# Moving the carry-state snapshot of the selective-scan loop from the scalar engine to GpSimd

A Trainium2 kernel in raw Bass, reviewed for correctness before it was run.

## The reference

~~~python
import numpy as np
import jax
import jax.numpy as jnp
def _softmax(x, axis=-1):
    return jax.nn.softmax(x, axis=axis)
def _gelu(x):
    return jax.nn.gelu(x, approximate=True)
def _silu(x):
    return jax.nn.silu(x)
def _sigmoid(x):
    return jax.nn.sigmoid(x)
def _layernorm(x, axis=-1, eps=1e-05):
    m = jnp.mean(x, axis=axis, keepdims=True)
    v = jnp.var(x, axis=axis, keepdims=True)
    return (x - m) / jnp.sqrt(v + eps)
def _scatter_add(tgt, idx, src, axis=0):
    return tgt.at[idx].add(src)
def _segment_sum(src, seg, n):
    return jax.ops.segment_sum(src, seg, n)
kernel_name = 'mk_conv_preact_d2_conv_nchw512_r2_0f2770'
def setup_inputs(seed: int=0):
    np.random.seed(seed)
    _w = jnp.asarray
    def _rec_inputs():
        import jax
        import jax.numpy as jnp
        _gk = jax.random.key(seed)
        x = -0.0002928 + 1 * jax.random.normal(jax.random.fold_in(_gk, 1), (2, 256, 32, 32), jnp.float32)
        return x
    x = _rec_inputs()
    def _L0_conv_setup():
        import jax, jax.numpy as jnp
        import numpy as np
        DIM, D_STATE, EXPAND, D_CONV = (256, 16, 2, 4)
        D_INNER = EXPAND * DIM
        DT_RANK = (DIM + 15) // 16
        EPS = 1e-05
        def _clamp(x):
            return jnp.clip(x, -10.0, 10.0)
        def _layernorm(x, w, b):
            mu = x.mean(-1, keepdims=True)
            var = x.var(-1, keepdims=True)
            return (x - mu) * jax.lax.rsqrt(var + EPS) * w + b
        key = jax.random.key(seed)
        ks = jax.random.split(key, 8)
        B, H, W = (2, 32, 32)
        def rn(k, shape, s=0.02):
            return jax.random.normal(k, shape, jnp.float32) * s
        return {'x': jax.random.normal(ks[0], (B, DIM, H, W), jnp.float32), 'norm_w': jnp.ones((DIM,), jnp.float32), 'norm_b': jnp.zeros((DIM,), jnp.float32), 'in_proj_w': rn(ks[1], (2 * D_INNER, DIM)), 'conv_w': rn(ks[2], (D_INNER, 1, D_CONV), 0.1), 'conv_b': jnp.zeros((D_INNER,), jnp.float32), 'x_proj_w': rn(ks[3], (DT_RANK + 2 * D_STATE, D_INNER)), 'dt_proj_w': rn(ks[4], (D_INNER, DT_RANK), 0.1), 'dt_proj_b': jnp.log(jnp.expm1(jnp.full((D_INNER,), 0.01, jnp.float32))), 'A_log': jnp.log(jnp.broadcast_to(jnp.arange(1, D_STATE + 1, dtype=jnp.float32), (D_INNER, D_STATE))), 'D': jnp.ones((D_INNER,), jnp.float32), 'out_proj_w': rn(ks[5], (DIM, D_INNER))}
    _L0_conv_all = _L0_conv_setup()
    _L0_conv_in = {k: v for k, v in _L0_conv_all.items() if k in ('norm_w', 'norm_b', 'in_proj_w', 'conv_w', 'conv_b', 'x_proj_w', 'dt_proj_w', 'dt_proj_b', 'A_log', 'D', 'out_proj_w')}
    del _L0_conv_all
    def _L1_conv_setup():
        import jax, jax.numpy as jnp
        import numpy as np
        DIM = 8
        HEADS = 32
        TOTAL = HEADS * DIM
        QKV_C = 3 * TOTAL
        PW_GROUPS = 3 * HEADS
        GSZ = QKV_C // PW_GROUPS
        EPS_ATT = 1e-15
        EPS_BN = 1e-05
        def _forward(x, qkv_w, dw_w, pw_w, proj_w, bn_gamma, bn_beta, bn_mean, bn_var):
            B, _, H, W = x.shape
            qkv = jnp.einsum('bchw,oc->bohw', x, qkv_w)
            agg = jax.lax.conv_general_dilated(qkv, dw_w, window_strides=(1, 1), padding=((2, 2), (2, 2)), feature_group_count=QKV_C, dimension_numbers=('NCHW', 'OIHW', 'NCHW'))
            agg = agg.reshape(B, PW_GROUPS, GSZ, H, W)
            agg = jnp.einsum('bgihw,goi->bgohw', agg, pw_w).reshape(B, QKV_C, H, W)
            qkv_cat = jnp.concatenate([qkv, agg], axis=1)
            N = H * W
            t = qkv_cat.reshape(B, -1, 3 * DIM, N)
            q = jax.nn.relu(t[:, :, :DIM])
            k = jax.nn.relu(t[:, :, DIM:2 * DIM])
            v = t[:, :, 2 * DIM:]
            v = jnp.concatenate([v, jnp.ones_like(v[:, :, :1])], axis=2)
            vk = jnp.einsum('bhdn,bhen->bhde', v, k)
            out = jnp.einsum('bhde,bhen->bhdn', vk, q)
            out = out[:, :, :-1] / (out[:, :, -1:] + EPS_ATT)
            out = out.reshape(B, -1, H, W)
            out = jnp.einsum('bchw,oc->bohw', out, proj_w)
            inv = bn_gamma / jnp.sqrt(bn_var + EPS_BN)
            out = out * inv[None, :, None, None] + (bn_beta - bn_mean * inv)[None, :, None, None]
            return out
        key = jax.random.key(seed)
        ks = jax.random.split(key, 10)
        B, C, H, W = (8, 256, 32, 32)
        OUT_C = 256
        x = jax.random.normal(ks[0], (B, C, H, W), dtype=jnp.float32)
        qkv_w = jax.random.normal(ks[1], (QKV_C, C), dtype=jnp.float32) * 0.02
        dw_w = jax.random.normal(ks[2], (QKV_C, 1, 5, 5), dtype=jnp.float32) * 0.05
        pw_w = jax.random.normal(ks[3], (PW_GROUPS, GSZ, GSZ), dtype=jnp.float32) * 0.1
        proj_w = jax.random.normal(ks[4], (OUT_C, 2 * TOTAL), dtype=jnp.float32) * 0.02
        bn_gamma = jnp.ones((OUT_C,), jnp.float32)
        bn_beta = jnp.zeros((OUT_C,), jnp.float32)
        bn_mean = jax.random.normal(ks[5], (OUT_C,), dtype=jnp.float32) * 0.01
        bn_var = jax.random.uniform(ks[6], (OUT_C,), minval=0.5, maxval=1.5, dtype=jnp.float32)
        return {'x': x, 'qkv_w': qkv_w, 'dw_w': dw_w, 'pw_w': pw_w, 'proj_w': proj_w, 'bn_gamma': bn_gamma, 'bn_beta': bn_beta, 'bn_mean': bn_mean, 'bn_var': bn_var}
    _L1_conv_all = _L1_conv_setup()
    _L1_conv_in = {k: v for k, v in _L1_conv_all.items() if k in ('qkv_w', 'dw_w', 'pw_w', 'proj_w', 'bn_gamma', 'bn_beta', 'bn_mean', 'bn_var')}
    del _L1_conv_all
    return {'x': x, 'L0_conv_norm_w': _L0_conv_in['norm_w'], 'L0_conv_norm_b': _L0_conv_in['norm_b'], 'L0_conv_in_proj_w': _L0_conv_in['in_proj_w'], 'L0_conv_conv_w': _L0_conv_in['conv_w'], 'L0_conv_conv_b': _L0_conv_in['conv_b'], 'L0_conv_x_proj_w': _L0_conv_in['x_proj_w'], 'L0_conv_dt_proj_w': _L0_conv_in['dt_proj_w'], 'L0_conv_dt_proj_b': _L0_conv_in['dt_proj_b'], 'L0_conv_A_log': _L0_conv_in['A_log'], 'L0_conv_D': _L0_conv_in['D'], 'L0_conv_out_proj_w': _L0_conv_in['out_proj_w'], 'L1_conv_qkv_w': _L1_conv_in['qkv_w'], 'L1_conv_dw_w': _L1_conv_in['dw_w'], 'L1_conv_pw_w': _L1_conv_in['pw_w'], 'L1_conv_proj_w': _L1_conv_in['proj_w'], 'L1_conv_bn_gamma': _L1_conv_in['bn_gamma'], 'L1_conv_bn_beta': _L1_conv_in['bn_beta'], 'L1_conv_bn_mean': _L1_conv_in['bn_mean'], 'L1_conv_bn_var': _L1_conv_in['bn_var']}
def reference(x, L0_conv_norm_w, L0_conv_norm_b, L0_conv_in_proj_w, L0_conv_conv_w, L0_conv_conv_b, L0_conv_x_proj_w, L0_conv_dt_proj_w, L0_conv_dt_proj_b, L0_conv_A_log, L0_conv_D, L0_conv_out_proj_w, L1_conv_qkv_w, L1_conv_dw_w, L1_conv_pw_w, L1_conv_proj_w, L1_conv_bn_gamma, L1_conv_bn_beta, L1_conv_bn_mean, L1_conv_bn_var):
    import jax
    import jax.numpy as jnp
    def _L0_conv_ref(x, norm_w, norm_b, in_proj_w, conv_w, conv_b, x_proj_w, dt_proj_w, dt_proj_b, A_log, D, out_proj_w):
        import jax, jax.numpy as jnp
        import numpy as np
        DIM, D_STATE, EXPAND, D_CONV = (256, 16, 2, 4)
        D_INNER = EXPAND * DIM
        DT_RANK = (DIM + 15) // 16
        EPS = 1e-05
        def _clamp(x):
            return jnp.clip(x, -10.0, 10.0)
        def _layernorm(x, w, b):
            mu = x.mean(-1, keepdims=True)
            var = x.var(-1, keepdims=True)
            return (x - mu) * jax.lax.rsqrt(var + EPS) * w + b
        B, C, H, W = x.shape
        L = H * W
        x = _clamp(x)
        xs = x.reshape(B, C, L).transpose(0, 2, 1)
        xs = _clamp(_layernorm(xs, norm_w, norm_b))
        xz = xs @ in_proj_w.T
        xin, z = jnp.split(xz, 2, axis=-1)
        xc = jax.lax.conv_general_dilated(xin.transpose(0, 2, 1), conv_w, (1,), [(D_CONV - 1, 0)], feature_group_count=D_INNER)
        xc = jax.nn.silu(xc + conv_b[None, :, None]).transpose(0, 2, 1)
        xdbl = xc @ x_proj_w.T
        dt = xdbl[..., :DT_RANK]
        Bm = xdbl[..., DT_RANK:DT_RANK + D_STATE]
        Cm = xdbl[..., DT_RANK + D_STATE:]
        dt = jax.nn.softplus(dt @ dt_proj_w.T + dt_proj_b)
        A = -jnp.exp(A_log)
        def step(h, inp):
            dt_t, B_t, C_t, x_t = inp
            dA = jnp.exp(dt_t[..., None] * A)
            h = dA * h + (dt_t * x_t)[..., None] * B_t[:, None, :]
            y = jnp.einsum('bdn,bn->bd', h, C_t)
            return (h, y)
        scan_xs = (dt.transpose(1, 0, 2), Bm.transpose(1, 0, 2), Cm.transpose(1, 0, 2), xc.transpose(1, 0, 2))
        h0 = jnp.zeros((B, D_INNER, D_STATE), xc.dtype)
        _, ys = jax.lax.scan(step, h0, scan_xs)
        y = ys.transpose(1, 0, 2) + xc * D
        y = y * jax.nn.silu(z)
        out = y @ out_proj_w.T
        out = _clamp(out)
        out = _layernorm(out, jnp.ones((C,), out.dtype), jnp.zeros((C,), out.dtype))
        out = out.transpose(0, 2, 1).reshape(B, C, H, W)
        return _clamp(out)
    def _L1_conv_ref(x, qkv_w, dw_w, pw_w, proj_w, bn_gamma, bn_beta, bn_mean, bn_var):
        import jax, jax.numpy as jnp
        import numpy as np
        DIM = 8
        HEADS = 32
        TOTAL = HEADS * DIM
        QKV_C = 3 * TOTAL
        PW_GROUPS = 3 * HEADS
        GSZ = QKV_C // PW_GROUPS
        EPS_ATT = 1e-15
        EPS_BN = 1e-05
        def _forward(x, qkv_w, dw_w, pw_w, proj_w, bn_gamma, bn_beta, bn_mean, bn_var):
            B, _, H, W = x.shape
            qkv = jnp.einsum('bchw,oc->bohw', x, qkv_w)
            agg = jax.lax.conv_general_dilated(qkv, dw_w, window_strides=(1, 1), padding=((2, 2), (2, 2)), feature_group_count=QKV_C, dimension_numbers=('NCHW', 'OIHW', 'NCHW'))
            agg = agg.reshape(B, PW_GROUPS, GSZ, H, W)
            agg = jnp.einsum('bgihw,goi->bgohw', agg, pw_w).reshape(B, QKV_C, H, W)
            qkv_cat = jnp.concatenate([qkv, agg], axis=1)
            N = H * W
            t = qkv_cat.reshape(B, -1, 3 * DIM, N)
            q = jax.nn.relu(t[:, :, :DIM])
            k = jax.nn.relu(t[:, :, DIM:2 * DIM])
            v = t[:, :, 2 * DIM:]
            v = jnp.concatenate([v, jnp.ones_like(v[:, :, :1])], axis=2)
            vk = jnp.einsum('bhdn,bhen->bhde', v, k)
            out = jnp.einsum('bhde,bhen->bhdn', vk, q)
            out = out[:, :, :-1] / (out[:, :, -1:] + EPS_ATT)
            out = out.reshape(B, -1, H, W)
            out = jnp.einsum('bchw,oc->bohw', out, proj_w)
            inv = bn_gamma / jnp.sqrt(bn_var + EPS_BN)
            out = out * inv[None, :, None, None] + (bn_beta - bn_mean * inv)[None, :, None, None]
            return out
        return _forward(x, qkv_w, dw_w, pw_w, proj_w, bn_gamma, bn_beta, bn_mean, bn_var)
    def _gn(v, G=32, eps=1e-05):
        B_, C_, H_, W_ = v.shape
        g = v.reshape(B_, G, C_ // G, H_, W_)
        m = jnp.mean(g, axis=(2, 3, 4), keepdims=True)
        s = jnp.var(g, axis=(2, 3, 4), keepdims=True)
        return ((g - m) / jnp.sqrt(s + eps)).reshape(v.shape)
    def _ln_c(v, eps=1e-06):
        m = jnp.mean(v, axis=1, keepdims=True)
        s = jnp.var(v, axis=1, keepdims=True)
        return (v - m) / jnp.sqrt(s + eps)
    def _ln_t(v, eps=1e-05):
        m = jnp.mean(v, axis=-1, keepdims=True)
        s = jnp.var(v, axis=-1, keepdims=True)
        return (v - m) / jnp.sqrt(s + eps)
    def _to_tokens(v):
        B_, C_, H_, W_ = v.shape
        return v.reshape(B_, C_, H_ * W_).transpose(0, 2, 1)
    def _from_tokens(t, like):
        B_, C_, H_, W_ = like.shape
        return t.transpose(0, 2, 1).reshape(B_, C_, H_, W_)
    x = x + _L0_conv_ref(_gn(x), L0_conv_norm_w, L0_conv_norm_b, L0_conv_in_proj_w, L0_conv_conv_w, L0_conv_conv_b, L0_conv_x_proj_w, L0_conv_dt_proj_w, L0_conv_dt_proj_b, L0_conv_A_log, L0_conv_D, L0_conv_out_proj_w)
    x = x + _L1_conv_ref(_gn(x), L1_conv_qkv_w, L1_conv_dw_w, L1_conv_pw_w, L1_conv_proj_w, L1_conv_bn_gamma, L1_conv_bn_beta, L1_conv_bn_mean, L1_conv_bn_var)
    return x
_drawn_inputs = setup_inputs
def setup_inputs(seed=0):
    import zlib
    import numpy as np
    out = dict(_drawn_inputs(seed))
    spreads = {'L0_conv_norm_w': (1.0, 0.2),
     'L0_conv_norm_b': (0.0, 0.1),
     'L0_conv_conv_b': (0.0, 0.1),
     'L0_conv_dt_proj_b': (-4.600166320800781, 0.6),
     'L0_conv_D': (1.0, 0.6),
     'L1_conv_bn_gamma': (1.0, 0.6),
     'L1_conv_bn_beta': (0.0, 0.1)}
    factors = {'L0_conv_x_proj_w': 28.817,
     'L0_conv_dt_proj_w': 60.778,
     'L0_conv_A_log': 31.373,
     'L1_conv_qkv_w': 5.535,
     'L1_conv_dw_w': 8.0,
     'L1_conv_pw_w': 8.0,
     'L1_conv_proj_w': 5.714,
     'L1_conv_bn_mean': 6.613,
     'L1_conv_bn_var': 8.0}
    for name, (base, spread) in spreads.items():
        noise = np.random.default_rng([zlib.crc32(name.encode()), seed]).standard_normal(out[name].shape)
        drawn = base * np.exp(spread * noise) if base else spread * noise
        out[name] = jnp.asarray(drawn.astype(out[name].dtype))
    for name, factor in factors.items():
        out[name] = (out[name] * factor).astype(out[name].dtype)
    return out
~~~

## The kernel before

This version passed the check below.

Parts that the change does not touch are left out, as marked.

~~~python
import itertools
from contextlib import ExitStack
import concourse.bass as bass
from concourse import mybir
ALU = mybir.AluOpType
ACT = mybir.ActivationFunctionType
F32 = mybir.dt.float32
BF16 = mybir.dt.bfloat16
P = 128
B = 2
C = 256
CT = C // P
HW = 32
L = HW * HW
HALF = 512
DI = 512
DT_ = DI // P
NS = 16
R = 16
XD = R + 2 * NS
KC = 4
OCT = P // NS
NG = B * DT_
BLOCKS = 2 * B
QN = 4
NQ = NS // QN
STEPS = BLOCKS * NQ * DT_
QC = 3 * C
QT = QC // P
HD = 8
PATCH_W = 4
EDGE = 2
AROWS = HW // 2 + EDGE
ACOLS = HW // PATCH_W + 1
AREA = AROWS * ACOLS
ROWBLOCKS = 3
GROUPS = P // HD
WINDOW = 44
BLK = L // P
UNITS = B * BLK // 2
ORDER = (2, 4, 3, 5, 1, 0)
CONVS = 5
PADW = HW + 4
TAPN = 25
MADE = ((0, 0), (1, 0), (5, 0), (0, 1), (1, 1), (2, 0), (2, 1), (3, 0), (3, 1), (5, 1), (4, 0), (4, 1))
CHUNKS = 4
LARGEST = 3e38
CLAMP = 10.0
LN_EXP = "natural_log_exp_and_others"
EPS = 1e-5
EPS_ATT = 1e-15
def mamba_attention_kernel(nc, a, out):
    with ExitStack() as ctx:
        def sb(name, shape, dt=F32):
            return ctx.enter_context(nc.sbuf_tensor(name, shape, dt))
        def sem(name):
            return ctx.enter_context(nc.semaphore(name))
        X = sb("X", [P, B, CT, L])[:, :, :, :]
# ... lines 59 to 67 left out
        XG = X
        SQ = view(arena, 0, B, CT, L)
        RS = view(arena, 8192, B, L)
        XDB = view(arena, 16384, B, HALF)
        DTS = (view(arena, 12288, DT_, L), view(arena, 0, DT_, L))
        DXT = view(arena, 8192, NG, BLK, P)
        DXB = view(mid, 16384, 2, L)
        XC = view(mid, 0, NG, L)
        SZ = view(mid, 8192, NG, L)
        DTA = view(arena, 0, DT_, QN, HALF)
        DTX = tuple(DXT[:, 0:DT_, 4 * h:4 * h + 4, :].rearrange("p e j c -> p e (j c)") for h in range(2))
        DTZ = view(mid, 8192, 2, QN, HALF)
        DTR = (tuple(DTA[:, (g + 2) % DT_] for g in range(DT_)), tuple(DTA[:, (g + 2) % DT_] for g in range(DT_)),
               (DTX[0], DTA[:, 2], DTA[:, 3], DTA[:, 0]), (DTA[:, 1], DTX[1], DTZ[:, 0], DTZ[:, 1]))
        x_flat = X.rearrange("p b t l -> p (b t l)")
        DECAY = (arena[:, 18432:19456], arena[:, 19456:20480], mid[:, 16384:17408])
        DIAGD = view(mid, 18432, DT_, P)
        BT = view(mid, 18944, B, BLK, NS)
        CARRY = view(mid, 19200, B * DT_, NQ, QN)
        WOUT = view(arena, 0, DT_, C)
        PATCH = tuple(view(arena, 8 * AREA * s, 2, PATCH_W, AROWS, ACOLS) for s in range(2))
        PADQ = view(arena, 2 * 8 * AREA, PADW, PADW)
        TAKEN = tuple(view(arena, 5120 + GROUPS * B * AREA * s, GROUPS, B, AREA) for s in range(2))
        WCONV = tuple(view(arena, 15488 + 1536 * s, 8, ROWBLOCKS, HD, HD) for s in range(2))
        TAPW = view(arena, 18560, GROUPS, ROWBLOCKS, 2, PATCH_W)
        DEN = arena[:, 18944:18944 + HALF]
        VKB = tuple(arena[:, 19456 + 32 * i:19456 + 32 * i + 32] for i in range(2))
        VKT = tuple(arena[:, 19712 + P * i:19712 + P * i + P] for i in range(2))
        KSUM = view(arena, 4912, 6, 32)
        XOP = view(mid, 8192, UNITS, 2, C)
        STO = view(arena, 18944, 2 * UNITS, 6)
        MVO = view(arena, 19056, 2 * UNITS, 2)
        RSO = arena[:, 19088:19088 + 2 * UNITS]
        XG2 = view(mid, 0, B, CT, L)
        QR = (view(mid, 4096, 4, L), view(mid, 16512, 4, L))
        KT = view(mid, 8192, B, 2, BLK, P)
        VT = view(mid, 12288, B, 2, BLK, QN, 33)
        WIN = sb("WIN", [P, CT, 2 * DI])[:, :, :]
        win_flat = WIN.rearrange("p t n -> p (t n)")
        WQ = win_flat[:, 0:CT * QC].rearrange("p (t n) -> p t n", t=CT)
        win_rest = win_flat[:, CT * QC:]
        HB = tuple(t.rearrange("p (g l) -> p g l", g=QN) for t in (x_flat[:, 0:2048], x_flat[:, 2048:4096], arena[:, 16384:18432], win_flat))
        spare = sb("spare", [P, L])
        CROW = view(spare, 0, 2, HALF)
        WPR = sb("WPR", [P, 4, C])[:, :, :]
        small = sb("small", [P, QT * P])
        XPW = view(small, 0, DT_, XD)
        TAPR = view(small, 0, GROUPS, WINDOW)
        DWQ, PWQ = small[:, 704:704 + TAPN], small[:, 736:736 + HD]
        DTW = sb("DTW", [P, DI])
        FOLDED = ((win_rest[:, 0:C], win_rest[:, C:]), (view(mid, 0, 4, C)[:, 0], view(mid, 0, 4, C)[:, 1]),
# ... lines 119 to 121 left out
        AN = view(small, 192, DT_, NS)
        RATES = view(small, 256, DT_, NS)
        LATE = small[:, 320:512].rearrange("p (k g n) -> p k g n", k=3, g=DT_)
        RATEQ = view(small, 512, QN, DT_, NQ)
        LATEQ = small[:, 576:768].rearrange("p (i k g q) -> p i k g q", i=QN, k=3, g=DT_)
        SELQ = sb("SELQ", [P, 2, 32])
        SUMQ, HEADS = SELQ[:, 0], SELQ[:, 1]
        DTMAX = sb("DTMAX", [P, NG])
        COLS = sb("COLS", [P, 40])
        NW, NB = COLS[:, 0:2], COLS[:, 2:4]
        CW = COLS[:, 4:20].rearrange("p (t k) -> p t k", k=KC)
        CB, DTB, DD = COLS[:, 20:24], COLS[:, 24:28], COLS[:, 28:32]
        BNG, BNB, BNM, BNV = (COLS[:, 32 + 2 * i:34 + 2 * i] for i in range(4))
        PWR = sb("PWR", [P, QT * GROUPS, HD])
        ST = sb("ST", [P, 4, 2, 6])
        MV = sb("MV", [P, 4, 2])
        GM = sb("GM", [P, 4])
        GV = sb("GV", [P, 4])
        GR = sb("GR", [P, 4])
        EPSC = sb("EPSC", [P, 1])
        EPSA = sb("EPSA", [P, 1])
        KS, INV, SHF = small[:, 744:748], small[:, 748:750], small[:, 750:752]
        APROD = sb("APROD", [P, HW, HW])
        PS = ctx.enter_context(nc.psum_tensor("PS", [P, 8, HALF], F32))
# ... lines 146 to 151 left out
        TAPS = view(wpr_flat, 0, QT, HD, HD)
        taps_at = wpr_flat.offset
        RAW = (arena[:, 3888:4912], aprod)
        INVB = spare[:, 0:CT * P].rearrange("p (m c) -> p m c", m=CT)
        TMP = (spare[:, 0:HALF], spare[:, HALF:], arena[:, 19968:20480])
        DIAGB = tuple(tuple(t.rearrange("p (j c) -> p j c", c=P) for t in four) for four in (
            (wpr_flat[:, 0:HALF], wpr_flat[:, HALF:], aprod[:, 0:HALF], aprod[:, HALF:]),
            (mid[:, 17408:17920], mid[:, 17920:18432], mid[:, 19456:19968], mid[:, 19968:20480])))
        GN_PAIR = ((1, 0), (3, 3))
        MEAN_PAIR = (3, 0)
        VAR_PAIR = (1, 0)
# ... lines 163 to 172 left out
        STORED = [k for k in range(B * QT) if MADE[k][0] < CONVS]
# ... lines 174 to 201 left out
        LAST = [("fold", 7)] + [("project", v) for v in range(8)] + [("den", 3), ("begin", 8), ("begin", 9), ("begin", 10), ("begin", 11),
# ... lines 203 to 212 left out
        PIXEL_USES = to_pixels()
        RAWS = [k for k in range(B * QT) if not is_q(MADE[k][0])]
        def stored(slot, upto):
            return 64 * sum(is_q(q // CHUNKS) and q % 3 == slot for q in range(upto))
        c_rows = nc.dram_tensor("c_rows", (B, NS, L), F32, kind="Internal").ap()
        patch_rows = nc.dram_tensor("patch_rows", (B * QT, P * 8 * AREA + 8), F32, kind="Internal").ap()
        tap_rows = nc.dram_tensor("tap_rows", (2, QC, HD, WINDOW), F32, kind="Internal").ap()
        mix_rows = nc.dram_tensor("mix_rows", (HD, QC), F32, kind="Internal").ap()
        dt_rows = nc.dram_tensor("dt_rows", (NG, P, L), F32, kind="Internal").ap()
        names = """ld_dwq pwq_rd tap_rd mx_ps mq_rd ld_x_b0 ld_x_b1 ld_cst ld_cols ld_win ld_xp ld_dtw ld_taps st_taps ld_mix ld_pw ld_tap ld_w1 ld_x1 ld_c0 ld_c1 ld_dt0 ld_dt1 ld_dt2 ld_dt3 ld_sel ld_wo ld_g0 ld_g1 ld_g2 ld_g3 st_d0 st_d1 st_d2 ld_q0 ld_q1 ld_q2 raw_rd inv_rd inv_ps wpr_rd c_st dt_st0 dt_st1 dt_st2 dt_st3 dt_st4 dt_st5 dt_st6 dt_st7 cleared
            gn_bn gn_stat gn_mid in_pre in_out gn_mu_ps gn_dev gn_v gn_var_ps gn_ln gn_rstd gn_out
            ln_mu_ps ln_cent ln_sq ln_var_ps ln_lnv ln_rstd ln_mul ln_aff ln_out
            diagd_rd kept a_exp a_rd lim_inv rate_rd quad_ps quad_rd xi_ps c0_rd c1_self c1_rd xc_rd zi_ps sz_rd
            xd_ps xd_rd bt_ps bt_rd v_ps dt_rd top_rd dx_rd dxt_ps dxt_rd a0_rd
            zero_rd zero_d diagb_rd da_rd u_ps scan_rd carry_rd g_rd y_ps y_rd
            op_ps op_rd on_bn on_stat on_lnv on_rstd on_norm on_out bk_ps x1_rd
            pad_zero bn_ln bn_self bn_rd qkv_ps pad_rd q_rd tr_ps kv_rd one_set
            tap_mv wt_rd cv_ps cv_rd vk_ps ks_rd ksum_rd vkb_rd vkt_rd gw_ps gw_rd den_ps den_ln den_rd bc_ps o_rd pr_ps pr_rd st_out""".split()
        S = {n: sem(n) for n in names}
# ... lines 232 to 238 left out
        PAIR_USERS = ("z0 x6 V3 z2 z4 z6 V6 tr4 tr6 y0".split(),
# ... lines 240 to 242 left out
        LEFT_BY_HEAD = (("ln_lnv", 4), ("ln_lnv", 2), ("ld_cst", 16), ("ln_cent", 4))
# ... lines 244 to 256 left out
        def tile_pair(what, i):
            return pair(pair_of(what, i))
        def step_of(s):
            return s // (2 * NQ * DT_), s // (NQ * DT_) % 2, s // DT_ % NQ, s % DT_
        def dt(e):
            return DTS[e // DT_][:, e % DT_]
# ... lines 263 to 267 left out
        def _(sp):
# ... lines 269 to 296 left out
            def load_c(k):
                b, h, nq, _g = step_of(DT_ * k)
                for n in range(QN):
                    row = QN * nq + n
                    sp.dma_start(CROW[32 * n:32 * n + 32, k % 2, :],
                                 c_rows[b, row:row + 1, h * HALF:(h + 1) * HALF].broadcast_to([32, HALF])).then_inc(ld_crow[k % 2], 16)
# ... lines 303 to 372 left out
                sp.wait_ge(S["pad_rd"], 4 * k + 4)
                sp.dma_start(patch_rows[k, 0:P * 8 * AREA].rearrange("(p m) -> p m", p=P), PATCH[slot_of(k)[0]].rearrange("p y x a b -> p (y x a b)")).then_inc(st_patch[slot_of(k)[0]], 16)
            def take_patches(k, half):
                n, b = MADE[k]
                slot, use = slot_of(k)
                sp.wait_ge(st_patch[slot], 16 * use + 16)
                if n >= 2:
                    sp.wait_ge(S["cv_ps"], CHUNKS * (n - 2) + 2 * half + 2)
                for c in range(2):
                    rows = patch_rows[k, c:c + P * 8 * AREA].rearrange("(g r m) -> r g m", g=GROUPS, m=AREA)
                    sp.dma_start(TAKEN[n % 2][64 * c:64 * c + 64, 8 * half:8 * half + 8, b, :], rows[:, 8 * half:8 * half + 8, :]).then_inc(ld_taken[2 * (n % 2) + half], 16)
            def store_q(q):
                n, j = divmod(q, CHUNKS)
                sp.wait_ge(S["cv_rd"], q + 1)
                for pp in range(2):
                    rows = slice(GROUPS * (2 * j + pp), GROUPS * (2 * j + pp) + GROUPS)
                    for b in range(B):
                        at = (2 * pp + b) * P
                        sp.dma_start(QR[b][rows, 2 + ORDER[n], :], TMP[q % 3][:, at:at + P]).then_inc(ld_q[q % 3], 16)
            sp.wait_ge(S["st_taps"], 16 * QT * 4)
            load_taps(0)
            for k in (0, 1, 3, 4, 5, 6):
                store_patches(k)
                if MADE[k][0] < 2:
                    take_patches(k, 0)
                    take_patches(k, 1)
                if k == 0:
                    load_taps(1)
            for n in range(2, CONVS):
                one, two = MADE.index((n, 0)), MADE.index((n, 1))
                take_patches(one, 0)
                take_patches(two, 0)
                load_taps(n)
                if n < 4:
                    store_patches((7, 10)[n - 2])
                take_patches(one, 1)
                take_patches(two, 1)
                if n < 4:
                    store_patches((8, 11)[n - 2])
            for j in range(CHUNKS):
                store_q(4 * CHUNKS + j)
            for b in range(B):
                for m in range(CT):
                    sp.wait_ge(S["pr_rd"], 8 + 4 * b + 2 + m + 1)
                    sp.dma_start(out[b, m * P:(m + 1) * P, :], X[:, b, m]).then_inc(S["st_out"], 16)
            sp.wait_ge(S["st_out"], 16 * B * CT)
        @block.gpsimd
        def _(pool):
            pool.memset(EPSC[:, :], EPS).then_inc(S["cleared"], 1)
            pool.memset(EPSA[:, :], EPS_ATT).then_inc(S["cleared"], 1)
            pool.memset(DTW[:, :], 0.0).then_inc(S["cleared"], 1)
            pool.memset(wpr_flat[:, 0:QT * HD * HD], 0.0).then_inc(S["cleared"], 1)
            pool.memset(XDB[:, :, :], 1.0).then_inc(S["cleared"], 1)
            pool.wait_ge(S["ld_cst"], 16)
            pool.wait_ge(S["ld_cols"], 16)
            pool.tensor_tensor(DIAGD, IDENT.unsqueeze(1).broadcast_to([P, DT_, P]),
                               DD.unsqueeze(2).broadcast_to([P, DT_, P]), ALU.mult).then_inc(S["diagd_rd"], 1)
            def times_x(e):
                pool.wait_ge(S["xc_rd"], e + 1)
                pool.wait_ge(S["dt_rd"], e + 1)
                if e >= 2:
                    pool.wait_ge(S["dxt_ps"], e - 1)
                pool.tensor_tensor(DXB[:, e % 2], dt(e), XC[:, e], ALU.mult).then_inc(S["dx_rd"], 1)
            for e in range(NG):
                times_x(e)
            pool.wait_ge(S["dxt_ps"], NG - 1)
            pool.memset(mid[:, 16384 + HALF:16384 + HALF + 1], 0.0).then_inc(S["zero_d"], 1)
            for s in range(STEPS):
                b, h, nq, g = step_of(s)
                k = s // DT_
                pool.wait_ge(S["scan_rd"], 2 * s + 2)
                if h == 0:
                    pool.wait_ge(S["kept"], NQ * DT_ * b + DT_ * nq + g + 1)
                pool.wait_ge(ld_crow[k % 2], 16 * QN * (k // 2 + 1))
                pool.tensor_tensor(HB[s % 4], HB[s % 4], CROW[:, k % 2:k % 2 + 1, :].broadcast_to([P, QN, HALF]), ALU.mult).then_inc(S["g_rd"], 1)
            pool.wait_ge(S["u_ps"], 2 * STEPS)
            pool.wait_ge(S["scan_rd"], 2 * STEPS)
            pool.wait_ge(S["y_ps"], STEPS)
            def place_taps(n):
                pool.wait_ge(S["ld_tap"], 32 * (n + 1))
                if n:
                    pool.wait_ge(S["wt_rd"], 2 * ROWBLOCKS * n)
                rows = TAPR[:, :, 0:2 * ROWBLOCKS * HD - PATCH_W].rearrange("p g (k x) -> p g k x", x=PATCH_W)[:, :, ::2, :]
                for y in range(2):
                    pool.tensor_copy(TAPW[:, :, :, 1 - y, ::-1], rows[:, :, y::2, :]).then_inc(S["tap_mv"], 1)
            def mix_taps(h):
                n, half = divmod(h, 2)
                t = ORDER[n]
                shape = [P, 8, HD, HD]
                pool.wait_ge(S["tap_mv"], 2 * n + 2)
                pool.wait_ge(S["ld_pw"], 32)
                if h >= 2:
                    pool.wait_ge(S["cv_ps"], 2 * (h - 1))
                for y in range(ROWBLOCKS):
                    pool.tensor_tensor(WCONV[h % 2][:, :, y], TAPW[:, 8 * half:8 * half + 8, y].rearrange("p g y x -> p g (y x)").unsqueeze(2).broadcast_to(shape),
                                       PWR[:, GROUPS * t + 8 * half:GROUPS * t + 8 * half + 8, :].unsqueeze(3).broadcast_to(shape), ALU.mult).then_inc(S["wt_rd"], 1)
            place_taps(0)
            mix_taps(0)
            mix_taps(1)
            pool.wait_ge(S["op_ps"], UNITS)
            edges = arena[:, 0:2 * 8 * AREA]
            by_pixel = edges.rearrange("p (k a b) -> p k a b", a=AROWS, b=ACOLS)
            for row in (0, AROWS - 1):
                pool.memset(by_pixel[:, :, row, :], 0.0).then_inc(S["pad_zero"], 1)
            by_row = edges.rearrange("p (k x a b) -> p k x a b", x=PATCH_W, a=AROWS, b=ACOLS)
            pool.memset(by_row[:, :, 0:2, 1:AROWS - 1, 0], 0.0).then_inc(S["pad_zero"], 1)
            pool.memset(by_row[:, :, 2:4, 1:AROWS - 1, ACOLS - 1], 0.0).then_inc(S["pad_zero"], 1)
            for part in (PADQ[:, 0:EDGE, :], PADQ[:, PADW - EDGE:, :], PADQ[:, EDGE:PADW - EDGE, 0:EDGE], PADQ[:, EDGE:PADW - EDGE, PADW - EDGE:]):
                pool.memset(part, 0.0).then_inc(S["pad_zero"], 1)
            pool.wait_ge(S["ld_dwq"], 32)
            pool.wait_ge(S["gn_var_ps"], 2 * B)
            heads = [P, P // HD, HD]
            pool.tensor_tensor(GRP8.rearrange("p (g o) -> p g o", o=HD), MASK.rearrange("p (g o) -> p g o", o=HD), PWQ.unsqueeze(1).broadcast_to(heads), ALU.mult).then_inc(S["pwq_rd"], 1)
            for n in range(1, CONVS):
                place_taps(n)
                mix_taps(2 * n)
                mix_taps(2 * n + 1)
        @block.scalar
        def _(act):
            act.dma_start(COLS[:, :], a["cols"]).then_inc(S["ld_cols"], 16)
            act.dma_start(cst[:, :, :], a["cst"]).then_inc(S["ld_cst"], 16)
            act.dma_start(AN[:, :, :], a["alogr"].rearrange("(g p) n -> p g n", p=P)).then_inc(S["ld_xp"], 16)
            act.dma_start(SELQ[:, :, :].rearrange("p k c -> p (k c)"), a["selr"]).then_inc(S["ld_sel"], 16)
            act.preload_act_table_set(LN_EXP)
            act.wait_ge(S["cleared"], 2)
            def group_rstd(n):
                ph, b = divmod(n, B)
                cols = slice(CT * b, CT * b + CT)
                act.wait_ge(S["gn_var_ps"], n + 1)
                act.activation(GR[:, cols], bank(GN_PAIR[ph][b], 1)[:, 0:CT], ACT.Ln, bias=EPSC[:, :]).then_inc(S["gn_ln"], 1)
                act.wait_ge(S["gn_ln"], n + 1)
                act.activation(GR[:, cols], GR[:, cols], ACT.Exp, scale=-0.5).then_inc(S["gn_rstd"], 1)
            def squares(b, c):
                part = slice(c * HALF, (c + 1) * HALF)
                for t in range(CT):
                    act.wait_ge(S["ln_cent"], 4 * b + 2 * c + t + 1)
                    act.activation(SQ[:, b, t, part], XG[:, b, t, part], ACT.Square).then_inc(S["ln_sq"], 1)
            def pixel_rstd(b, c):
                dst = RS[:, b, c * HALF:(c + 1) * HALF]
                act.wait_ge(S["ln_var_ps"], 2 * b + c + 1)
                act.activation(dst, bank(VAR_PAIR[b], c), ACT.Ln, bias=EPSC[:, :]).then_inc(S["ln_lnv"], 1)
                act.wait_ge(S["ln_lnv"], 2 * b + c + 1)
                act.activation(dst, dst, ACT.Exp, scale=-0.5).then_inc(S["ln_rstd"], 1)
            def pixel_affine(b, c):
                for t in range(CT):
# ... lines 518 to 548 left out
            def take_xdbl(b):
                act.wait_ge(S["xd_ps"], b + 1)
                act.wait_ge(S["cleared"], 5)
                for c in range(2):
                    rows = slice(64 * c, 64 * c + XD)
                    act.activation(XDB[rows, b], bank(pair_of("xd", b), 0)[rows, :], ACT.Copy).then_inc(S["xd_rd"], 1)
            def take_rates():
                act.wait_ge(S["quad_ps"], 1)
                act.activation(RATEQ.rearrange("p i g q -> p (i g q)"), bank(pair_of("rates", 0), 0)[:, 0:QN * NS], ACT.Copy).then_inc(S["quad_rd"], 1)
            def take_bt(b):
                act.wait_ge(S["bt_ps"], b + 1)
                act.activation(BT[:, b].rearrange("p (c j) n -> p c (j n)", c=2), tile_pair("xd", b).rearrange("p (c n) -> p c n", c=2)[:, :, 0:4 * NS], ACT.Copy).then_inc(S["bt_rd"], 1)
            def softplus(e):
                act.wait_ge(S["v_ps"], e + 1)
                act.activation(dt(e), tile_pair("V", e), ACT.Softplus).then_inc(S["dt_rd"], 1)
            def take_dxt(e):
                act.wait_ge(S["dxt_ps"], e + 1)
                if e >= DT_:
                    act.wait_ge(S["dx_rd"], e - DT_ + 1)
                    act.wait_ge(dt_st[e - DT_], 16)
                    act.wait_ge(S["a0_rd"], e - DT_ + 1)
                act.activation(DXT[:, e].rearrange("p j c -> p (j c)"), tile_pair("tr", e), ACT.Copy).then_inc(S["dxt_rd"], 1)
            def half_way(e):
                b, g = divmod(e, DT_)
                act.wait_ge(S["rate_rd"], b + 1)
                act.activation(LATE[:, 1 + b, g, :], rates_of(b)[:, g, :], ACT.Exp, scale=dt(e)[:, HALF:HALF + 1]).then_inc(S["a0_rd"], 1)
            def take_halves():
                act.wait_ge(S["quad_ps"], 2)
                act.activation(LATEQ.rearrange("p i k g q -> p (i k g q)"), bank(pair_of("halves", 0), 0)[:, 0:3 * QN * NS], ACT.Copy).then_inc(S["quad_rd"], 1)
            def diagonals(k, n):
                b, h, nq, _g = step_of(DT_ * k)
                if nq == h == 0:
                    act.wait_ge(S["bt_rd"], b + 1)
                if k == 1:
                    if n < 2:
                        act.wait_ge(S["dxt_ps"], NG)
                if k >= 2:
                    act.wait_ge(S["u_ps"], 2 * DT_ * (k - 1))
                for j in range(4):
                    act.activation(DIAGB[k % 2][n][:, j, :], IDENT, ACT.Copy,
                                   scale=BT[:, b, 4 * h + j, QN * nq + n:QN * nq + n + 1]).then_inc(S["diagb_rd"], 1)
            first_tap(0)
            first_tap(1)
            pixel_rstd(1, 0)
            pixel_rstd(1, 1)
            first_tap(2)
            pixel_affine(1, 0)
            pixel_affine(1, 1)
            first_tap(3)
            silu_conv(0)
            silu_conv(1)
            silu_conv(2)
            silu_gate(0)
            first_tap(4)
            silu_conv(3)
            first_tap(5)
            take_xdbl(0)
            take_bt(0)
            softplus(0)
            softplus(1)
            first_tap(6)
            softplus(2)
            take_dxt(0)
            softplus(3)
            take_dxt(1)
            first_tap(7)
            act.wait_ge(S["st_taps"], 16 * QT * 4)
            diagonals(0, 0)
            diagonals(0, 1)
            silu_conv(4)
            silu_gate(1)
            silu_conv(5)
            silu_gate(2)
            take_dxt(2)
            silu_gate(3)
            take_dxt(3)
            silu_conv(6)
            silu_gate(4)
            silu_conv(7)
            silu_gate(5)
            take_rates()
            diagonals(0, 2)
            diagonals(0, 3)
            take_xdbl(1)
            take_bt(1)
            silu_gate(6)
            silu_gate(7)
            softplus(4)
            softplus(5)
            softplus(6)
            softplus(7)
            act.preload_act_table_set(LN_EXP)
            def decay(q):
                s, p = divmod(q, 2)
                b, h, nq, g = step_of(s)
                if q >= 3:
                    act.wait_ge(S["scan_rd"], q - 2)
                if q == 2:
                    act.wait_ge(S["dxt_ps"], NG - 1)
                if p == 0 and nq == 0:
                    act.wait_ge(ld_dt[g], 16 * QN * (2 * b + h + 1))
                for i in (2 * p, 2 * p + 1):
                    at, first = (i - 2 * p) * HALF, i % 2
                    act.activation(DECAY[q % 3][:, at + first:at + HALF], DTR[2 * b + h][g][:, i, first:HALF], ACT.Exp,
                                   scale=rates_at(b)[:, i, g, nq:nq + 1]).then_inc(S["da_rd"], 1)
            def keep_last(s):
                b, h, nq, g = step_of(s)
                if h == 0:
                    act.wait_ge(S["scan_rd"], 2 * s + 2)
                    act.activation(CARRY[:, DT_ * b + g, nq, :], HB[s % 4][:, :, HALF - 1], ACT.Copy).then_inc(S["kept"], 1)
            half_way(0)
            decay(0)
            decay(1)
            half_way(1)
            take_dxt(4)
            for e in range(2, 6):
                half_way(e)
            take_dxt(5)
            decay(2)
            half_way(6)
            half_way(7)
            decay(3)
            take_dxt(6)
            keep_last(0)
            decay(4)
            take_dxt(7)
            decay(5)
            diagonals(1, 2)
            diagonals(1, 3)
            keep_last(1)
            decay(6)
            diagonals(1, 0)
            decay(7)
            diagonals(1, 1)
            for s in range(DT_, STEPS):
                k, g = divmod(s, DT_)
                keep_last(s - 2)
                decay(2 * s)
                if s == DT_ + 1:
                    take_halves()
                if k + 1 < STEPS // DT_:
                    diagonals(k + 1, g)
                decay(2 * s + 1)
            for u in range(UNITS):
                out_rstd(u)
                if u == UNITS // 2 + 1:
                    group_rstd(2)
            act.activation(INV[:, :], BNV, ACT.Ln, bias=EPSC[:, :]).then_inc(S["bn_ln"], 1)
            act.wait_ge(S["bn_ln"], 1)
            act.activation(INV[:, :], INV[:, :], ACT.Exp, scale=-0.5).then_inc(S["bn_ln"], 1)
            def take_qkv(k):
                n, b = MADE[k]
                act.wait_ge(S["qkv_ps"], k + 1)
                src = pair(qkv_pair(k)).rearrange("p (a y b x) -> p y x a b", y=2, b=HW // PATCH_W, x=PATCH_W)
                if n == CONVS:
                    if b:
                        act.wait_ge(S["tap_rd"], TAPN)
                    else:
                        act.wait_ge(S["pad_zero"], 8)
                    for r in range(0, HW, HD):
                        act.activation(PADQ[:, EDGE + r:EDGE + r + HD, EDGE:EDGE + HW], pair(qkv_pair(k))[:, r * HW:(r + HD) * HW].rearrange("p (y x) -> p y x", x=HW), ACT.Copy).then_inc(S["pad_rd"], 1)
                    inner = PADQ[:, EDGE:EDGE + HW, EDGE:EDGE + HW].rearrange("p (a y) (b x) -> p y x a b", y=2, x=PATCH_W)
                    act.wait_ge(S["pad_rd"], 4 * k + 4)
                    q = QR[b][:, ORDER[n]].rearrange("p (y x a b) -> p y x a b", y=2, x=PATCH_W, b=HW // PATCH_W)
                    for y in range(2):
                        for x in (0, 2):
                            act.activation(q[:, y, x:x + 2], inner[:, y, x:x + 2], ACT.Relu).then_inc(S["q_rd"], 1)
                    return
                slot, use = slot_of(k)
                if use:
                    act.wait_ge(st_patch[slot], 16 * use)
                else:
                    act.wait_ge(S["pad_zero"], 8)
                to = PATCH[slot]
                for y in range(2):
                    act.activation(to[:, y, 2:4, 1:AROWS - 1, 0:ACOLS - 1], src[:, y, 0:2], ACT.Copy).then_inc(S["pad_rd"], 1)
                    act.activation(to[:, y, 0:2, 1:AROWS - 1, 1:ACOLS], src[:, y, 2:4], ACT.Copy).then_inc(S["pad_rd"], 1)
                if not is_q(n):
                    i = RAWS.index(k)
                    if i >= 2:
                        act.wait_ge(S["tr_ps"], PIXEL_USES.index((RAWS[i - 2], 1)) + 1)
                    act.activation(RAW[i % 2], pair(qkv_pair(k)), ACT.Copy).then_inc(S["raw_rd"], 1)
                if is_q(n):
                    act.wait_ge(S["pad_rd"], 4 * k + 4)
                    q = QR[b][:, ORDER[n]].rearrange("p (y x a b) -> p y x a b", y=2, x=PATCH_W, b=HW // PATCH_W)
                    for y in range(2):
                        act.activation(q[:, y, 0:2], to[:, y, 2:4, 1:AROWS - 1, 0:ACOLS - 1], ACT.Relu).then_inc(S["q_rd"], 1)
                        act.activation(q[:, y, 2:4], to[:, y, 0:2, 1:AROWS - 1, 1:ACOLS], ACT.Relu).then_inc(S["q_rd"], 1)
            def take_raw(k, half):
                n, b = MADE[k]
                e = PIXEL_USES.index((k, half))
                act.wait_ge(S["tr_ps"], e + 1)
                if n >= 2:
                    act.wait_ge(S["vk_ps"], b + 1)
                src = bank(2, e % 2).rearrange("p (k c) -> p k c", c=P)
                if ORDER[n] < 4:
                    act.activation(KT[:, b, 0, 4 * half:4 * half + 4, :], src, ACT.Relu).then_inc(S["kv_rd"], 1)
                else:
                    act.wait_ge(S["one_set"], 1)
                    act.activation(VT[:, b, 0, 4 * half:4 * half + 4, :, 0:32], src.rearrange("p k (q c) -> p k q c", q=QN), ACT.Copy).then_inc(S["kv_rd"], 1)
            def take_conv(q):
                n, j = divmod(q, CHUNKS)
                e = PIXEL_USES.index(q)
                act.wait_ge(S["tr_ps"], e + 1)
                if n >= 2:
                    act.wait_ge(S["vk_ps"], 4)
                src = bank(2, e % 2).rearrange("p (b c r) -> p b c r", b=B, r=HD)
                cols = slice(32 * j, 32 * j + 32)
                if ORDER[n] < 4:
                    act.activation(KT[:, :, 1, :, cols].rearrange("p b r c -> p b c r"), src, ACT.Relu).then_inc(S["kv_rd"], 1)
                else:
                    act.activation(VT[:, :, 1, :, j, 0:32].rearrange("p b r c -> p b c r"), src, ACT.Copy).then_inc(S["kv_rd"], 1)
            def take_mix(b):
                act.wait_ge(S["mx_ps"], b + 1)
# ... lines 763 to 766 left out
            def folded(s):
                b, w = group_of(s)
                act.wait_ge(S["gw_ps"], s + 1)
                if w % 2:
                    act.wait_ge(S["qkv_ps"], B * QT)
                act.activation(FOLDED[w][b], bank(3, s % 2)[:, 0:C], ACT.Copy).then_inc(S["gw_rd"], 1)
            def reciprocal(a):
                act.wait_ge(S["den_ps"], a + 1)
# ... lines 775 to 816 left out
        def _(pe):
# ... lines 818 to 946 left out
            def inputs(s, p):
                b, h, nq, g = step_of(s)
                k, q = s // DT_, 2 * s + p
                pe.wait_ge(S["diagb_rd"], 16 * k + 16)
                if h == 0 and nq == 0:
                    pe.wait_ge(S["dxt_rd"], DT_ * b + g + 1)
                if s == 0:
                    pe.wait_ge(*freed("u", p))
                if q >= 2:
                    pe.wait_ge(S["scan_rd"], q - 1)
                if h:
                    pe.wait_ge(S["carry_rd"], NQ * b + nq + 1)
                for i in (2 * p, 2 * p + 1):
                    for j in range(4):
# ... lines 961 to 963 left out
                        if h and j == 0 and i % 2:
                            for n in range(QN):
                                pe.matmul(PS[32 * n:32 * n + 32, 4 + i, 0:1], IDENT[:, 32 * n:32 * n + 32], CARRY[:, DT_ * b + g, nq, i:i + 1], start=False, stop=True)
                mm.then_inc(S["u_ps"], 1)
            def state_sum(s, c):
                b, h, nq, g = step_of(s)
                at = c * HALF // 2
                part = slice(at, at + HALF // 2)
                pe.wait_ge(S["g_rd"], s + 1)
                if s in (0, 2):
                    pe.wait_ge(*freed("y", s // 2))
                if nq == 0 and s >= DT_ * NQ:
                    pe.wait_ge(S["y_rd"], s // (DT_ * NQ) * DT_ - DT_ + g + 1)
                if nq == 1 + c:
                    for i in range(QN):
                        pe.matmul(PS[32 * i:32 * i + 32, g, part], DIAGD[:, g, 32 * i:32 * i + 32], XC[:, DT_ * b + g, h * HALF + at:h * HALF + at + HALF // 2],
                                  start=False, stop=False)
                for i in range(QN):
                    mm = pe.matmul(PS[32 * i:32 * i + 32, g, part], SUMQ[:, :], HB[s % 4][:, i, part], start=(nq == 0 and c == 0), stop=(nq == NQ - 1 and c == 1))
                if c:
                    mm.then_inc(S["y_ps"], 1)
# ... lines 985 to 1010 left out
            def out_back(u):
# ... lines 1012 to 1024 left out
                mm.then_inc(S["bk_ps"], 1)
            pe.wait_ge(S["scan_rd"], 2 * STEPS - 1)
            pe.wait_ge(S["ld_wo"], 16)
            out_proj(0)
# ... lines 1029 to 1032 left out
            state_sum(STEPS - 1, 1)
            pe.wait_ge(S["scan_rd"], 2 * STEPS)
            out_proj(2)
            out_back(0)
# ... lines 1037 to 1240 left out
        def _(dve):
# ... lines 1242 to 1359 left out
            def scan(s, p):
                b, h, nq, g = step_of(s)
                q = 2 * s + p
                start = CARRY[:, DT_ * b + g, nq, 2 * p:2 * p + 1] if h else 0.0
                if p == 0 and s >= 4:
                    dve.wait_ge(S["y_ps"], s - 3)
# ... lines 1366 to 1374 left out
                dve.wait_ge(S["u_ps"], q + 1)
                dve.tensor_tensor_scan(HB[s % 4][:, 2 * p:2 * p + 2, :].rearrange("p g l -> p (g l)"), DECAY[q % 3], pair(2 + p), start, ALU.mult, ALU.add).then_inc(S["scan_rd"], 1)
            def carry(b, nq):
                part = CARRY[:, DT_ * b:DT_ * b + DT_, nq, 1::2]
                dve.wait_ge(S["quad_rd"], 2)
                dve.wait_ge(S["kept"], NQ * DT_ * b + DT_ * nq + DT_)
                dve.tensor_tensor(part, part, LATEQ[:, 1::2, 1 + b, :, nq].rearrange("p i g -> p g i"), ALU.mult).then_inc(S["carry_rd"], 1)
            def gate(s):
                b, h, _nq, g = step_of(s)
                dve.wait_ge(S["sz_rd"], DT_ * b + g + 1)
                dve.wait_ge(S["y_ps"], s + 1)
                part = slice(h * HALF, (h + 1) * HALF)
                dve.tensor_tensor(XC[:, DT_ * b + g, part], PS[:, g, :], SZ[:, DT_ * b + g, part], ALU.mult).then_inc(S["y_rd"], 1)
            for s in range(STEPS):
                scan(s, 0)
                scan(s, 1)
                b, h, nq, _g = step_of(s - 3)
                if s >= 3 and h == 0 and s % DT_ == 2:
                    carry(b, nq)
                if s >= 3 and step_of(s - 3)[2] == NQ - 1:
                    gate(s - 3)
            def clamp_output(u):
# ... lines 1397 to 1572 left out
def kernel(**inputs):
# ... lines 1574 to 1597 left out
    for name, t in laid.items():
        t = _np.ascontiguousarray(t)
        arrays[f"in_{name}"] = t
        args[name] = nc.dram_tensor(f"in_{name}", t.shape, _mybir.dt.from_np(t.dtype), kind="ExternalInput").ap()
    out = nc.dram_tensor("out_0", (B, C, L), F32, kind="ExternalOutput").ap()
# ... lines 1603 to 1606 left out
~~~

## The change

In the first half of each batch, the last column of every scanned state block must be saved in `CARRY` before GpSimd multiplies the block in place by the C rows. The change gives that four-element copy to GpSimd, directly ahead of its own multiply. The scalar engine's `keep_last` calls and the cross-engine wait on `kept` go away. ScalarE is left with decays and diagonals in the loop, and GpSimd no longer waits for a snapshot queued behind them.

~~~diff
--- before.py
+++ after.py
@@ -441,9 +441,9 @@
                 b, h, nq, g = step_of(s)
                 k = s // DT_
                 pool.wait_ge(S["scan_rd"], 2 * s + 2)
                 if h == 0:
-                    pool.wait_ge(S["kept"], NQ * DT_ * b + DT_ * nq + g + 1)
+                    pool.tensor_copy(CARRY[:, DT_ * b + g, nq, :], HB[s % 4][:, :, HALF - 1]).then_inc(S["kept"], 1)
                 pool.wait_ge(ld_crow[k % 2], 16 * QN * (k // 2 + 1))
                 pool.tensor_tensor(HB[s % 4], HB[s % 4], CROW[:, k % 2:k % 2 + 1, :].broadcast_to([P, QN, HALF]), ALU.mult).then_inc(S["g_rd"], 1)
             pool.wait_ge(S["u_ps"], 2 * STEPS)
             pool.wait_ge(S["scan_rd"], 2 * STEPS)
@@ -650,13 +650,8 @@
                 for i in (2 * p, 2 * p + 1):
                     at, first = (i - 2 * p) * HALF, i % 2
                     act.activation(DECAY[q % 3][:, at + first:at + HALF], DTR[2 * b + h][g][:, i, first:HALF], ACT.Exp,
                                    scale=rates_at(b)[:, i, g, nq:nq + 1]).then_inc(S["da_rd"], 1)
-            def keep_last(s):
-                b, h, nq, g = step_of(s)
-                if h == 0:
-                    act.wait_ge(S["scan_rd"], 2 * s + 2)
-                    act.activation(CARRY[:, DT_ * b + g, nq, :], HB[s % 4][:, :, HALF - 1], ACT.Copy).then_inc(S["kept"], 1)
             half_way(0)
             decay(0)
             decay(1)
             half_way(1)
@@ -668,22 +663,19 @@
             half_way(6)
             half_way(7)
             decay(3)
             take_dxt(6)
-            keep_last(0)
             decay(4)
             take_dxt(7)
             decay(5)
             diagonals(1, 2)
             diagonals(1, 3)
-            keep_last(1)
             decay(6)
             diagonals(1, 0)
             decay(7)
             diagonals(1, 1)
             for s in range(DT_, STEPS):
                 k, g = divmod(s, DT_)
-                keep_last(s - 2)
                 decay(2 * s)
                 if s == DT_ + 1:
                     take_halves()
                 if k + 1 < STEPS // DT_:
~~~

## The check

The check is the build for the chip, then a run in the instruction-level simulator with its race detector on. The run must end, and the outputs must be finite and agree with the reference within bounds. The ways it can end:

A. it passes
B. a data race: two accesses to the same memory (SBUF, PSUM or DRAM) that nothing orders, a PSUM bank conflict among them
C. a semaphore race: a wait that different increments can meet, or an increment or clear that is not ordered with a wait and can change what the wait sees
D. deadlock or hang: instructions wait on each other for ever, whether the build finds the cycle, the simulator stops, or the run times out
E. NaN or inf turns up in an output or on the way
F. wrong values: finite, but they differ from the reference by more than the check allows
G. a read of memory that was never written or still holds another tile's data, or an access out of bounds
H. the build refuses the kernel: no space, an operand or instruction that the hardware rules do not allow, or a check of the builder such as low-precision accumulation
I. the chip stops the program with an error

## The review, before the run

**Snapshot against in-place multiply (`HB[s % 4]`).** This place deserves the least trust. GpSimd reads `HB[s % 4][:, :, HALF - 1]` and then rewrites the whole block with `pool.tensor_tensor(HB[s % 4], HB[s % 4], ...)`. The old wait on `kept` is gone, and the `ld_crow` wait between the two says nothing about the copy. What remains is one engine's program order over a write-after-read.

Both instructions cover all 128 partitions, so each Q7 core reads and rewrites only its own 16. The Trainium skill's GPSIMD Engine Reference has a core start its next instruction after finishing its share of the current one. Its hazard is a read of partitions that another core wrote, which does not occur here.

The values are therefore safe. The open question is whether the race detector accepts this order without a semaphore. Elsewhere the kernel does guard same-engine reuse: `place_taps` waits on `wt_rd`, and `take_dxt` waits on `a0_rd`. Those guards may be caution, but they keep a race report possible.

**Scan before snapshot.** `pool.wait_ge(S["scan_rd"], 2 * s + 2)` still precedes the copy. Both DVE scans of step s, covering all four states, have completed.

**Reuse of HB by step s+4.** DVE waits `y_ps >= s - 3` before scan s. That implies the state sum of step s-4, hence `g_rd >= s - 3`, hence GpSimd's multiply of s-4. The copy precedes that multiply on the same queue. HB is not overwritten under the snapshot.

**Count of `kept`.** Steps with h = 0 are 0..15 and 32..47, giving 32 increments, all now from GpSimd in order. After step (b, nq, g) the count is 16b + 4nq + g + 1. DVE's `carry` waits for 16b + 4nq + 4, the group's last step. For b=0, nq=0 that is 4, reached at s=3; for b=1, nq=3 it is 32, reached at s=47. There is one producer and no semaphore ambiguity.

**Readers of CARRY.** `carry` rewrites the odd states after its `kept` wait and increments `carry_rd`. PE waits `carry_rd >= NQ*b + nq + 1` before reading an odd state. DVE's scan start reads states 0 and 2, after that `kept` wait on its own queue. `carry(0, 0)` runs at s=6 and first use is s=16; `carry(0, 3)` runs at s=18 and first use is s=28. Each (b, g, nq) slot is snapshotted once, so the copy overwrites no live carry.

**Deadlock.** At s=4m+2, DVE waits for GpSimd's copy of s-3, whose scans are already done. That copy queues behind the multiply of s-4, which DVE's own scan s already required through `y_ps`. `ld_crow` was already in this chain. No new cycle appears.

**Order lost on ScalarE.** `keep_last(s - 2)` waited for `scan_rd` 2s-2. `decay(2*s)` follows at once with q=2s and waits for q-2, the same number. In the prologue, `keep_last(0)` and `keep_last(1)` waited for 2 and 4; `decay(4)` and `decay(6)` wait for 2 and 4. The intervening `diagonals` and `take_dxt` keep their own `dxt_ps`, `u_ps`, `dx_rd`, `dt_st` and `a0_rd` waits.

**Memory aliases.** `CARRY` is mid 19200..19328, clear of `BT` (18944..19200) and of `DIAGB[1]` (17408..18432 and 19456..20480). `QR[1]` covers it later, after the scan's PE and DVE readers. GpSimd's first write follows `scan_rd >= 2`, which itself follows ScalarE's decay and PE's inputs, so older users are ordered.

**Legality and numerics.** Source and destination are both [128, 4] fp32 in SBUF; the source step is 512 elements along the free axis and partitions come from dim 0. `pool.tensor_copy` is already used in `place_taps`. The copy takes the state before the C multiply, as before, so values are unchanged. No byte is newly left unwritten.

Chances: A 56%, B 37%, C 1%, D 2%, E 0.5%, F 1.5%, G 0.5%, H 1%, I 0.5%.

Forecast: A.

## The result

The version failed with a data race.

~~~text
RaceCondition: Single-core race (core 0)
WRITE(X) without proper synchronization with prior op READ(X) which is Pool instruction #21, but this WRITE is only synchronized with Pool instructions through #18.
Prior Instruction I-529 :  PL TensorCopy wait:S[scan_rd]>=2 out=[dt.float32@mid_set+19200:[[20608, 128], [1, 4]]] in=[dt.float32@X_set+511:[[4096, 128], [512, 4]]]  update:S[kept]++1
Current Instruction I-531 :  PL TensorTensor wait:S[ld_c0]>=64 out=[dt.float32@X_set:[[4096, 128], [1, 2048]]] in=[dt.float32@X_set:[[4096, 128], [1, 2048]], dt.float32@spare_set:[[1024, 128], [0, 4], [1, 512]]] op=AluOpType.mult  update:S[g_rd]++1
~~~

## The repair

A later version passed the same check. Against the failing version:

~~~diff
--- before.py
+++ after.py
@@ -437,18 +437,19 @@
                 times_x(e)
             pool.wait_ge(S["dxt_ps"], NG - 1)
             pool.memset(mid[:, 16384 + HALF:16384 + HALF + 1], 0.0).then_inc(S["zero_d"], 1)
             for s in range(STEPS):
                 b, h, nq, g = step_of(s)
                 k = s // DT_
                 pool.wait_ge(S["scan_rd"], 2 * s + 2)
                 if h == 0:
                     pool.tensor_copy(CARRY[:, DT_ * b + g, nq, :], HB[s % 4][:, :, HALF - 1]).then_inc(S["kept"], 1)
+                    pool.wait_ge(S["kept"], NQ * DT_ * b + DT_ * nq + g + 1)
                 pool.wait_ge(ld_crow[k % 2], 16 * QN * (k // 2 + 1))
                 pool.tensor_tensor(HB[s % 4], HB[s % 4], CROW[:, k % 2:k % 2 + 1, :].broadcast_to([P, QN, HALF]), ALU.mult).then_inc(S["g_rd"], 1)
             pool.wait_ge(S["u_ps"], 2 * STEPS)
             pool.wait_ge(S["scan_rd"], 2 * STEPS)
             pool.wait_ge(S["y_ps"], STEPS)
             def place_taps(n):
                 pool.wait_ge(S["ld_tap"], 32 * (n + 1))
                 if n:
                     pool.wait_ge(S["wt_rd"], 2 * ROWBLOCKS * n)
~~~

## Why

The fault lies in what the change put where the `kept` wait had been. In each step with h = 0, GpSimd now issues

`pool.tensor_copy(CARRY[:, DT_ * b + g, nq, :], HB[s % 4][:, :, HALF - 1]).then_inc(S["kept"], 1)`

and then

`pool.tensor_tensor(HB[s % 4], HB[s % 4], CROW[...]..., ALU.mult)`.

The copy reads four columns of the block and the multiply overwrites all of it. The only wait between them is `pool.wait_ge(ld_crow[k % 2], ...)`. That wait concerns the C rows arriving by DMA and carries no word of the copy's completion. The wait on `scan_rd` stands before the copy, so it cannot cover it either. Only issue order on one engine remains.

The message fits step 0. The copy's wait is `scan_rd>=2`, and 2 * s + 2 = 2 gives s = 0. Its source is `X_set+511` with a step of 512 and a count of 4. That is the last column of each of the four states in `HB[0]`, which is `x_flat[:, 0:2048]`. Its target, `mid_set+19200`, is the start of `CARRY`. The multiply waits for `ld_c0>=64`, which is 16 * QN * (0 + 1). It writes 2048 elements from the start of X, so it overwrites the elements the copy reads.

The detector says the write is synchronized with Pool only through #18, while the read is Pool #21. Being later in the Pool queue did not count as synchronization. A completed wait that follows from the earlier instruction does count.

Before the change, ScalarE made the snapshot, and GpSimd waited on `kept` before multiplying. That wait ordered the read before the write. The change moved the read to GpSimd and dropped the wait as though one queue replaced it.

The repair adds one line after the copy:

`pool.wait_ge(S["kept"], NQ * DT_ * b + DT_ * nq + g + 1)`.

All increments of `kept` now come from GpSimd, one per step with h = 0. There are 32 in all: steps 0 to 15 and 32 to 47. The threshold is 16b + 4nq + g + 1, which counts the copies up to and including the current one. It is 1 at step 0, 16 at step 15, 17 at step 32 and 32 at step 47. The wait therefore passes only once this very copy has completed, and the multiply comes after it.

This supplies a real ordering, so it cures the race as the checker defines it and does not hide it. It cannot block for ever by itself, because the copy it waits for is already issued and needs nothing that comes later.

The repaired version keeps the rest of the change: `keep_last` is still gone from ScalarE, the copy is still on GpSimd, and `carry` still waits on the same `kept` counts. Since that version passed, removing the ScalarE waits was not the cause. The lines for the `ld_crow` wait and DVE's `carry` have nothing to do with the fault.

Some things stay open. The message reports one pair. The other 31 steps with h = 0 have the same code, but no run shows them reported. How the detector numbers Pool instructions, and which wait brought its knowledge to #18, is not shown.

## On a chip

Probably only the checker objects, though no chip run is shown. The Trainium skill's GPSIMD Engine Reference gives each Q7 core its own 16 partitions and has it start the next Pool instruction after finishing its share of the last; its hazard is a read of what a different core wrote. Here the copy and the multiply both cover the same 128 partitions, so by that account each core reads its columns before it overwrites them.

## The review in hindsight

The review found the right pair, called it the place that deserves the least trust, and gave B 37%, but chose A. The step that went wrong follows "The open question is whether the race detector accepts this order without a semaphore." It had argued that the values were safe on the chip, then let that weigh on a question about the checker. It discounted the kernel's own guards with "Those guards may be caution, but they keep a race report possible."

One of those guards is the same case. `mix_taps` reads `TAPW` on GpSimd and increments `wt_rd`. `place_taps` later overwrites `TAPW` on GpSimd, and first does `pool.wait_ge(S["wt_rd"], 2 * ROWBLOCKS * n)`. That is a read followed by a write on one Pool queue, with a self-wait in a version that passed. `mix_taps` also waits on `tap_mv`, which GpSimd itself increments. Such self-waits were the best evidence to hand of what the check demands, and the new pair was without one.

The counts of `kept`, the absence of deadlock and the order lost on ScalarE were judged rightly; the repaired run agrees.

## What to carry to other kernels

When work moves onto GpSimd, the engine that used to wait for it, do not drop the wait along with the crossing unless another wait or an explicit drain orders the two accesses. This race detector did not accept queue order on GpSimd as ordering a read before a later overwrite; a wait on the earlier instruction's own semaphore satisfied it. Judge safety on the chip and acceptance by the checker as two separate questions. Self-waits already in a passing kernel are evidence for the second.
